# A change to a kernel

A Trainium2 kernel in Tile for eight cores. Each change is traced through the code before it is run; then its result is given, and at the end why.

## The inputs

From the reference program:

~~~python
kernel_name = 'mk_prb_d2_jaxref_r8_cb4391'
~~~

The reference program's inputs, by name, type and shape, before any split over the cores:

~~~text
L0_attn_x: bfloat16 [2, 1024, 128]
L0_attn_ln_w: bfloat16 [128]
L0_attn_ln_b: bfloat16 [128]
L0_attn_qkv_w: bfloat16 [384, 128]
L0_attn_qkv_b: bfloat16 [384]
L0_attn_out_w: bfloat16 [128, 128]
L0_attn_out_b: bfloat16 [128]
L0_ffn_gate_w: bfloat16 [128, 64]
L0_ffn_gate_b: bfloat16 [64]
L0_ffn_w1: bfloat16 [64, 128, 512]
L0_ffn_b1: bfloat16 [64, 512]
L0_ffn_w2: bfloat16 [64, 512, 128]
L0_ffn_b2: bfloat16 [64, 128]
L1_attn_W_rvk: bfloat16 [384, 128]
L1_attn_W_out: bfloat16 [128, 128]
L1_attn_time_decay: bfloat16 [128]
L1_attn_time_first: bfloat16 [128]
L1_ffn_Wg: bfloat16 [128, 8]
L1_ffn_W1: bfloat16 [8, 128, 256]
L1_ffn_b1: bfloat16 [8, 256]
L1_ffn_W2: bfloat16 [8, 256, 128]
L1_ffn_b2: bfloat16 [8, 128]
~~~

## The kernel

This version passes the check below.

~~~python
import numpy as np
import ml_dtypes
import concourse.bass as bass
from concourse import mybir
F32 = mybir.dt.float32
BF = mybir.dt.bfloat16
I32 = mybir.dt.int32
AF = mybir.ActivationFunctionType
OP = mybir.AluOpType
AX = mybir.AxisListType
GROUPS = [list(range(8))]
LN2 = 0.6931471805599453
def input_shard_spec():
    e8 = ("core_a", "core_b", "hbm")
    return {
        "L0_ffn_w1": (e8, None, None),
        "L0_ffn_b1": (e8, None),
        "L0_ffn_w2": (e8, None, None),
        "L0_ffn_b2": (e8, None),
    }
def _consts():
    r = np.arange(128)
    ident = np.eye(128)
    us = (r[:, None] < r[None, :]).astype(np.float32)
    ones = np.ones((128, 128))
    blk8 = (r[:, None] // 8 == r[None, :] // 8).astype(np.float32)
    iota_c = np.ascontiguousarray(np.broadcast_to((np.arange(512) // 8 - 128)[None, :], (128, 512))).astype(ml_dtypes.bfloat16)
    cb = np.concatenate([ident, blk8, us, ones], axis=1).astype(ml_dtypes.bfloat16)
    wt = np.zeros((2, 16, 8, 16, 8), np.float32)
    for b in range(2):
        for s0 in range(16):
            for s1 in range(16):
                if (s0 // 2) ^ (4 * b) < (s1 // 2) ^ (4 * b):
                    for e in range(8):
                        wt[b, s0, e, s1, e] = 1
    wt = wt.reshape(256, 128).astype(ml_dtypes.bfloat16)
    cf = np.zeros((128, 20 + 256), np.float32)
    for s in range(4):
        cf[:, s] = 16 * s + r // 8 - 128
    for e in range(8):
        cf[:, 4 + e] = r % 8 == e
    for v in range(8):
        cf[:, 12 + v] = (r // 8) % 8 == v
    cf[:, 20:] = np.arange(256)[None, :]
    c8 = np.zeros((128, 512 + 1024), np.float32)
    for e in range(8):
        c8[e, 0:512] = np.arange(512) % 8 == e
        c8[e, 512:] = np.arange(1024) // 128 == e
    c8 = c8.astype(ml_dtypes.bfloat16)
    ct = np.zeros((8, 16), np.float32)
    for me in range(8):
        for q in range(8):
            if q // 4 == me // 4 and q < me:
                ct[me, q] = (me - 1 - q) * 256
            else:
                ct[me, 8 + q] = -1.0e30
    return cb, cf, c8, ct, iota_c, wt
def kernel(tc, ins, outs):
    nc = tc.nc
    out = outs[0].rearrange("b n d -> (b n) d")
    xf = ins["L0_attn_x"].rearrange("b n d -> (b n) d")
    V, S, G, T = nc.vector, nc.scalar, nc.gpsimd, nc.tensor
    cb_np, cf_np, c8_np, ct_np, io_np, wt_np = _consts()
    d_cb = nc.inline_tensor(cb_np, "k_cb")
    scr = nc.dram_tensor("k_scr", [128, 2048], BF)
    d_cf = nc.inline_tensor(cf_np, "k_cf")
    d_c8 = nc.inline_tensor(c8_np, "k_c8")
    d_ct = nc.inline_tensor(ct_np, "k_ct")
    d_io = nc.inline_tensor(io_np, "k_io")
    d_wt = nc.inline_tensor(wt_np, "k_wt")
    with tc.sbuf_pool(name="sb", bufs=1) as sb, \
            tc.sbuf_pool(name="wk", bufs=2) as wk, \
            tc.sbuf_pool(name="ep", bufs=3) as ep, \
            tc.psum_pool(name="pS", bufs=2) as pS, \
            tc.psum_pool(name="pO", bufs=1) as pO, \
            tc.psum_pool(name="pM", bufs=3) as pM:
        def st(shape, dt, name):
            return sb.tile(shape, dt, name=name)
        def ps1(shape=(128, 512), dt=F32):
            return pM.tile(list(shape), dt, name="m", tag="m")
        cols = [0.0]
        def MM(o, lhsT, rhs, **kw):
            n = 1
            for d in rhs.shape[1:]:
                n *= d
            cols[0] += n * lhsT.shape[0] / 128.0
            T.matmul(o, lhsT=lhsT, rhs=rhs, **kw)
        def ps2():
            return pS.tile([128, 1024], F32, name="S", tag="S")
        pid = nc.sync.partition_id()
        bat = pid // 4
        xs = st([128, 18, 128], BF, "xs")
        cb = st([128, 512], BF, "cb")
        S.dma_start(out=cb[:], in_=d_cb[:, :])
        qw = st([128, 3, 128], BF, "qw")
        S.dma_start(out=qw[:], in_=ins["L0_attn_qkv_w"].rearrange("(a p) d -> p a d", p=128))
        nc.sync.dma_start(out=xs[:, 0:8, :].rearrange("p (a j) d -> p a (j d)", j=2),
                          in_=xf[bass.ds(bat * 1024, 1024), :].rearrange("(a p j) d -> p a (j d)", p=128, j=2))
        nc.sync.dma_start(out=xs[:, 8:10, :], in_=xf[bass.ds(pid * 256, 256), :].rearrange("(p h) d -> p h d", h=2))
        nc.sync.dma_start(out=xs[:, 10:18, :].rearrange("p (a j) d -> p a (j d)", j=2),
                          in_=xf[bass.ds((1 - bat) * 1024, 1024), :].rearrange("(a p j) d -> p a (j d)", p=128, j=2))
        qbr = st([128, 384], BF, "qbr")
        V.memset(qbr[:], 0.0)
        S.dma_start(out=qbr[0:1, :], in_=ins["L0_attn_qkv_b"][:].unsqueeze(0))
        S.preload_act_table_set("natural_log_exp_and_others")
        lnw = st([128, 2], BF, "lnw")
        gw = st([128, 72], BF, "gw")
        qb = st([128, 1], BF, "qb")
        gbb = st([128, 72], BF, "gbb")
        cf = st([128, 276], F32, "cf")
        with nc.allow_non_contiguous_dma(reason="small parameter vectors"):
            G.dma_start(out=lnw[:, 0:1], in_=ins["L0_attn_ln_w"][:].unsqueeze(1))
            G.dma_start(out=lnw[:, 1:2], in_=ins["L0_attn_ln_b"][:].unsqueeze(1))
            G.dma_start(out=gw[:, 0:64], in_=ins["L0_ffn_gate_w"][:, :])
            G.dma_start(out=cf[:], in_=d_cf[:, :])
            nc.sync.dma_start(out=gw[:, 64:72], in_=ins["L0_ffn_gate_w"][:, bass.ds(pid * 8, 8)])
            nc.sync.dma_start(out=gbb[:, 64:72], in_=ins["L0_ffn_gate_b"][bass.ds(pid * 8, 8)].unsqueeze(0).to_broadcast([128, 8]))
            G.dma_start(out=gbb[:, 0:64], in_=ins["L0_ffn_gate_b"][:].unsqueeze(0).to_broadcast([128, 64]))
            G.dma_start(out=qb[:], in_=ins["L0_attn_qkv_b"][256:384].unsqueeze(1))
        wt = st([128, 128], BF, "wt")
        nc.sync.dma_start(out=wt[:], in_=d_wt[bass.ds(bat * 128, 128), :])
        iota_c = st([128, 512], BF, "iota_c")
        nc.sync.dma_start(out=iota_c[:], in_=d_io[:, :])
        c8 = st([128, 1536], BF, "c8")
        nc.sync.dma_start(out=c8[:], in_=d_c8[:, :])
        w1 = st([128, 8, 512], BF, "w1")
        nc.sync.dma_start(out=w1[:], in_=ins["L0_ffn_w1"].rearrange("e d h -> d e h"))
        w2 = st([128, 8, 4, 128], BF, "w2")
        nc.sync.dma_start(out=w2[:].rearrange("p e t d -> p e (t d)"),
                          in_=ins["L0_ffn_w2"].rearrange("e (p t) d -> p e (t d)", p=128))
        b1 = st([128, 512], BF, "b1")
        b2 = st([128, 128], BF, "b2")
        ow = st([128, 128], BF, "ow")
        nc.sync.dma_start(out=ow[:], in_=ins["L0_attn_out_w"][:, :])
        obb = st([128, 128], BF, "obb")
        nc.sync.dma_start(out=obb[:], in_=ins["L0_attn_out_b"][:].unsqueeze(0).to_broadcast([128, 128]))
        rw = st([128, 3, 128], BF, "rw")
        nc.sync.dma_start(out=rw[:], in_=ins["L1_attn_W_rvk"].rearrange("(a p) d -> p a d", p=128))
        row = st([128, 128], BF, "row")
        nc.sync.dma_start(out=row[:], in_=ins["L1_attn_W_out"][:, :])
        tdf = st([128, 2], BF, "tdf")
        with nc.allow_non_contiguous_dma(reason="small parameter vectors"):
            nc.sync.dma_start(out=tdf[:, 0:1], in_=ins["L1_attn_time_decay"][:].unsqueeze(1))
            nc.sync.dma_start(out=tdf[:, 1:2], in_=ins["L1_attn_time_first"][:].unsqueeze(1))
        wg = st([128, 8], BF, "wg")
        nc.sync.dma_start(out=wg[:], in_=ins["L1_ffn_Wg"][:, :])
        m1 = st([128, 8, 256], BF, "m1")
        nc.sync.dma_start(out=m1[:], in_=ins["L1_ffn_W1"].rearrange("e d h -> d e h"))
        m2 = st([128, 8, 2, 128], BF, "m2")
        nc.sync.dma_start(out=m2[:].rearrange("p e t d -> p e (t d)"),
                          in_=ins["L1_ffn_W2"].rearrange("e (p t) d -> p e (t d)", p=128))
        mb1 = st([128, 256], BF, "mb1")
        mb2 = st([128, 1024], BF, "mb2")
        ct = st([128, 16], F32, "ct")
        nc.sync.dma_start(out=ct[:], in_=d_ct[bass.ds(pid, 1), :].to_broadcast([128, 16]))
        ident = cb[:, 0:128]
        blk8 = cb[:, 128:256]
        us = cb[:, 256:384]
        ones = cb[:, 384:512]
        ind_e = c8[:, 0:512]
        sel8 = c8[:, 512:1536]
        epsc = st([128, 4], F32, "epsc")
        G.memset(epsc[:, 0:1], 1e-5)
        G.memset(epsc[:, 1:2], 1e-10)
        G.memset(epsc[:, 2:3], 8 * LN2)
        G.memset(epsc[:, 3:4], 1.0)
        zw = st([128, 1], BF, "zw")
        V.memset(zw[:], 0.0)
        def keep(o):
            MM(o[:, 0:256], lhsT=zw[:, 0:1].to_broadcast([128, 128]), rhs=ident[:, 0:1].to_broadcast([128, 256]), start=False, stop=False, skip_group_check=True)
        v32 = st([128, 8, 16, 32], BF, "v32")
        V.memset(v32[:], 0.0)
        V.memset(v32[:, :, :, 8:9], 1.0)
        def warm(n):
            t = ps1()
            for _ in range(n):
                T.matmul(t[:], lhsT=zw[:, 0:1].to_broadcast([128, 128]), rhs=zw[:, 0:1].to_broadcast([128, 512]), start=True, stop=True, skip_group_check=True)
        def stats(x_ap, n, name):
            s6 = st([128, n, 6], F32, name + "6")
            for i in range(n):
                V.bn_stats(s6[:, i, :], x_ap[:, i, :])
            mean = st([128, n], F32, name + "m")
            dm = st([128, n], F32, name + "d")
            v = st([128, n], F32, name + "v")
            V.tensor_tensor(dm[:], s6[:, :, 1], s6[:, :, 4], op=OP.subtract)
            V.tensor_tensor(mean[:], s6[:, :, 1], s6[:, :, 4], op=OP.add)
            V.tensor_tensor(v[:], s6[:, :, 2], s6[:, :, 5], op=OP.add)
            V.scalar_tensor_tensor(dm[:], dm[:], 32.0, dm[:], op0=OP.mult, op1=OP.mult)
            V.tensor_tensor(v[:], v[:], dm[:], op=OP.add)
            V.tensor_scalar(mean[:], mean[:], 0.5, None, op0=OP.mult)
            return mean, v
        def rstd(v, n, name, scale=1.0 / 128, eps=0):
            t = st([128, n], F32, name + "l")
            r = st([128, n], F32, name + "r")
            S.activation(t[:], v[:], AF.Ln, bias=epsc[:, eps:eps + 1], scale=scale)
            S.activation(r[:], t[:], AF.Exp, scale=-0.5)
            return r
        man = tc.manual_schedule(engines={mybir.EngineType.PE, mybir.EngineType.Activation, mybir.EngineType.DVE})
        man.__enter__()
        warm(5)
        pw = ps1([128, 1024], BF)
        for a in range(3):
            T.transpose(pw[:, a * 128:(a + 1) * 128], qw[:, a, :], ident)
        wqT = st([128, 3, 128], BF, "wqT")
        S.copy(wqT[:].rearrange("p a b -> p (a b)"), pw[:, 0:384])
        lnwf = st([128, 2], F32, "lnwf")
        V.tensor_copy(lnwf[:], lnw[:])
        slot = list(range(8)) + list(range(10, 18))
        xT = st([128, 16, 128], BF, "xT")
        s6a = st([128, 10, 6], F32, "s6a")
        am = st([128, 10], F32, "am")
        av = st([128, 10], F32, "av")
        ad = st([128, 10], F32, "ad")
        al = st([128, 10], F32, "al")
        ar = st([128, 10], F32, "ar")
        r1 = st([128, 10], F32, "r1")
        def bn10(lo, hi):
            for i in range(lo, hi):
                V.bn_stats(s6a[:, i, :], xs[:, (i + 8) % 10, :])
        def stats10(lo, hi):
            z = slice(lo, hi)
            V.tensor_tensor(ad[:, z], s6a[:, z, 1], s6a[:, z, 4], op=OP.subtract)
            V.tensor_tensor(av[:, z], s6a[:, z, 2], s6a[:, z, 5], op=OP.add)
            V.scalar_tensor_tensor(ad[:, z], ad[:, z], 32.0, ad[:, z], op0=OP.mult, op1=OP.mult)
            V.tensor_tensor(av[:, z], av[:, z], ad[:, z], op=OP.add)
            V.tensor_tensor(am[:, z], s6a[:, z, 1], s6a[:, z, 4], op=OP.add)
            V.tensor_scalar(am[:, z], am[:, z], 0.5, None, op0=OP.mult)
        def rs10(lo, hi):
            z = slice(lo, hi)
            S.activation(al[:, z], av[:, z], AF.Ln, bias=epsc[:, 1:2], scale=(1 + 1e-5) / 128)
            S.activation(ar[:, z], al[:, z], AF.Exp, scale=-0.5)
        s6b = st([128, 8, 6], F32, "s6b")
        sm2 = st([128, 8], F32, "sm2")
        sv2 = st([128, 8], F32, "sv2")
        sd2 = st([128, 8], F32, "sd2")
        rl = st([128, 8], F32, "rl")
        r1b = st([128, 8], F32, "r1b")
        def bn8(lo, hi):
            for i in range(lo, hi):
                V.bn_stats(s6b[:, i, :], xs[:, 10 + i, :])
        def stats8():
            V.tensor_tensor(sd2[:], s6b[:, :, 1], s6b[:, :, 4], op=OP.subtract)
            V.tensor_tensor(sv2[:], s6b[:, :, 2], s6b[:, :, 5], op=OP.add)
            V.scalar_tensor_tensor(sd2[:], sd2[:], 32.0, sd2[:], op0=OP.mult, op1=OP.mult)
            V.tensor_tensor(sv2[:], sv2[:], sd2[:], op=OP.add)
            V.tensor_tensor(sm2[:], s6b[:, :, 1], s6b[:, :, 4], op=OP.add)
            V.tensor_scalar(sm2[:], sm2[:], 0.5, None, op0=OP.mult)
        xn2 = st([128, 10, 128], BF, "xn2")
        hT = st([128, 1280], BF, "hT")
        def h_t(lo, n, act):
            pt = pO.tile([128, 1024], BF, name="hq", tag="O") if n == 2 and lo >= 6 else ps1([128, 1024], BF)
            for i in range(n):
                T.transpose(pt[:, i * 128:(i + 1) * 128], xn2[:, lo + i, :], ident)
            if act:
                S.activation(hT[:, lo * 128:(lo + n) * 128], pt[:, 0:n * 128], AF.Identity, bias=lnwf[:, 1:2], scale=lnwf[:, 0:1])
            else:
                V.tensor_scalar(hT[:, lo * 128:(lo + n) * 128], pt[:, 0:n * 128], lnwf[:, 0:1], lnwf[:, 1:2], op0=OP.mult, op1=OP.add)
        def qk_bias(w, n, two):
            if two:
                t = ps2()
                u, ss = t[:, 0:n], t[:, 512:512 + n]
            elif n == 256:
                t = ps1()
                u, ss = t[:, 0:n], t[:, 256:256 + n]
            else:
                u, ss = ps1()[:], ps1()[:]
            T.matmul(u, lhsT=qbr[:, w * 128:(w + 1) * 128], rhs=ones[:, 0:1].to_broadcast([128, n]), start=True, stop=False)
            return u, ss
        def qk_norm(dst, w, src, n, name, uss):
            u, ss = uss
            T.matmul(u, lhsT=wqT[:, w, :], rhs=src, start=False, stop=True)
            yield
            sq = st([128, n], BF, name + "sq")
            S.activation(sq[:], u, AF.Square)
            yield
            T.matmul(ss, lhsT=blk8, rhs=sq[:], start=True, stop=True)
            lg = st([128, n], F32, name + "lg")
            S.activation(lg[:], ss, AF.Ln, scale=65536.0)
            rn = st([128, n], F32, name + "rn")
            S.activation(rn[:], lg[:], AF.Exp, scale=-0.5, bias=epsc[:, 2:3])
            V.scalar_tensor_tensor(dst, rn[:], 1e12, u, op0=OP.min, op1=OP.mult)
            yield
        qT = st([128, 256], BF, "qT")
        kT = st([128, 1024], BF, "kT")
        qm = st([128, 2, 8, 128], BF, "qm")
        lgt = st([128, 16, 72], F32, "lgt")
        t8 = st([128, 16, 8], F32, "t8")
        lps = {}
        def logits(i0):
            pl = lps[i0] = ps1()
            for i in range(4):
                MM(pl[:, i * 72:(i + 1) * 72], lhsT=xT[:, i0 + i, :], rhs=gch[:], start=True, stop=False)
                MM(pl[:, i * 72:(i + 1) * 72], lhsT=xT[:, i0 + i, :], rhs=gcl[:], start=False, stop=True)
        def lgraw(i0):
            S.copy(lgt[:, i0:i0 + 4, :].rearrange("p i e -> p (i e)"), lps[i0][:, 0:288])
        def r_all():
            S.activation(al[:], av[:], AF.Ln, bias=epsc[:, 0:1], scale=1.0 / 128)
            S.activation(r1[:], al[:], AF.Exp, scale=-0.5)
        def x_mm(k):
            pt = ps1([128, 1024], BF)
            for i in range(8):
                T.transpose(pt[:, i * 128:(i + 1) * 128], xs[:, slot[8 * k + i], :], ident)
            return pt
        def x_cp(pt, k, q, n):
            S.copy(xT[:, 8 * k + q:8 * k + q + n, :].rearrange("p a b -> p (a b)"), pt[:, q * 128:(q + n) * 128])
        def v_proj(k):
            pv = ps1()
            for i in range(4):
                T.matmul(pv[:, i * 128:(i + 1) * 128], lhsT=hT[:, (4 * k + i) * 128:(4 * k + i + 1) * 128], rhs=wqT[:, 2, :], start=True, stop=True)
            V.tensor_copy(v32[:, 4 * k:4 * k + 4, :, 0:8], pv[:].rearrange("p (i h d) -> p i h d", i=4, d=8))
        fz = [pO.tile([128, 512], F32, name="fz", tag="O")]
        def fill(n):
            for _ in range(n):
                T.matmul(fz[0][:, 0:128], lhsT=zw[:, 0:1].to_broadcast([128, 128]), rhs=zw[:, 0:1].to_broadcast([128, 128]), start=True, stop=True, skip_group_check=True)
        fill(3)
        p0 = x_mm(0)
        x_cp(p0, 0, 0, 8)
        bn10(0, 4)
        stats10(0, 4)
        rs10(0, 4)
        bq = qk_bias(0, 256, True)
        bk = qk_bias(1, 256, True)
        pg = ps1()
        T.matmul(pg[:, 0:72], lhsT=ones, rhs=gw[:], start=True, stop=True)
        gc = st([128, 72], F32, "gc")
        gch = st([128, 72], BF, "gch")
        gcl = st([128, 72], BF, "gcl")
        def xn2_v(p):
            i = (p + 8) % 10
            V.tensor_scalar(xn2[:, i, :], xs[:, i, :], am[:, p:p + 1], ar[:, p:p + 1], op0=OP.subtract, op1=OP.mult)
        V.scalar_tensor_tensor(gc[:], pg[:, 0:72], -1.0 / 128, gw[:], op0=OP.mult, op1=OP.add)
        V.tensor_copy(gch[:], gc[:])
        V.tensor_tensor(gcl[:], gc[:], gch[:], op=OP.subtract)
        bn10(4, 6)
        for p in range(4):
            xn2_v(p)
        p1 = x_mm(1)
        x_cp(p1, 1, 0, 4)
        fill(3)
        logits(0)
        fill(2)
        h_t(8, 2, True)
        bn10(6, 8)
        h_t(0, 2, False)
        lgraw(0)
        x_cp(p1, 1, 4, 4)
        fz[0] = pO.tile([128, 512], F32, name="fz", tag="O")
        fill(2)
        gq = qk_norm(qT[:], 0, hT[:, 1024:1280], 256, "q", bq)
        gk = qk_norm(kT[:, 0:256], 1, hT[:, 0:256], 256, "k0", bk)
        next(gq)
        next(gk)
        next(gq)
        next(gk)
        bn10(8, 10)
        stats10(4, 10)
        logits(4)
        logits(8)
        fill(3)
        bn8(0, 2)
        rs10(4, 10)
        lgraw(4)
        for p in range(4, 8):
            xn2_v(p)
        next(gq)
        for v in range(4):
            V.tensor_scalar(qm[:, :, v, :], qT[:].rearrange("p (h t) -> p h t", h=2), cf[:, 12 + v:13 + v], 0.0, op0=OP.mult, op1=OP.add)
        for v in range(4, 8):
            G.tensor_scalar(qm[:, :, v, :], qT[:].rearrange("p (h t) -> p h t", h=2), cf[:, 12 + v:13 + v], 0.0, op0=OP.mult, op1=OP.add)
        next(gk)
        h_t(2, 4, False)
        kb = qk_bias(1, 512, False)
        lgraw(8)
        r_all()
        bn8(2, 4)
        fill(4)
        def second_keys():
            g = qk_norm(kT[:, 256:768], 1, hT[:, 256:768], 512, "k1", kb)
            next(g)
            next(g)
            for p in (8, 9):
                xn2_v(p)
            h_t(6, 2, False)
            v_proj(0)
            bn8(4, 8)
            yield
            stats8()
            next(g)
            yield
            v_proj(1)
            logits(12)
            S.activation(rl[:], sv2[:], AF.Ln, bias=epsc[:, 0:1], scale=1.0 / 128)
            S.activation(r1b[:], rl[:], AF.Exp, scale=-0.5)
            route_a()
            yield
            lgraw(12)
            g = qk_norm(kT[:, 768:1024], 1, hT[:, 768:1024], 256, "k2", qk_bias(1, 256, False))
            next(g)
            next(g)
            route_b()
            yield
            next(steps)
            next(g)
            for i in range(16):
                G.tensor_scalar(xn[:, i, :], xs[:, slot[i], :], sr[:, i:i + 1], nmr[:, i:i + 1], op0=OP.mult, op1=OP.add)
            S.activation(wd[:], tdf[:, 0:1], AF.Exp)
            G.tensor_scalar(wd[:], wd[:], -1.0, 0.0, op0=OP.mult, op1=OP.add)
            G.tensor_copy(uf[:], tdf[:, 1:2])
            yield
        sr = st([128, 16], F32, "sr")
        nmr = st([128, 16], F32, "nmr")
        xn = st([128, 16, 128], BF, "xn")
        gbf = st([128, 72], F32, "gbf")
        wT = st([128, 5, 128], BF, "wT")
        owT, roT = wT[:, 0, :], wT[:, 4, :]
        obF = st([128, 128], F32, "obF")
        base = st([128, 2, 128], F32, "base")
        wd = st([128, 1], F32, "wd")
        uf = st([128, 1], F32, "uf")
        tw = st([128, 256], F32, "tw")
        wB = st([128, 256], F32, "wB")
        def scale_max(E, i0, r_):
            E.tensor_tensor(lgt[:, i0:i0 + 8, :], lgt[:, i0:i0 + 8, :], r_.unsqueeze(2).to_broadcast([128, 8, 72]), op=OP.mult)
            E.tensor_tensor(lgt[:, i0:i0 + 8, :], lgt[:, i0:i0 + 8, :], gbf[:].unsqueeze(1).to_broadcast([128, 8, 72]), op=OP.add)
            for i in range(i0, i0 + 8):
                V.max(t8[:, i, :], lgt[:, i, 0:64])
        def route_a():
            G.tensor_copy(gbf[:], gbb[:])
            G.tensor_copy(sr[:, 0:8], r1[:, 2:10])
            scale_max(G, 0, sr[:, 0:8])
        def route_b():
            G.tensor_copy(sr[:, 8:16], r1b[:])
            scale_max(V, 8, r1b[:])
            G.tensor_tensor(nmr[:, 0:8], am[:, 2:10], r1[:, 2:10], op=OP.mult)
            G.tensor_tensor(nmr[:, 8:16], sm2[:], r1b[:], op=OP.mult)
            for z in (slice(0, 8), slice(8, 16)):
                G.tensor_scalar(nmr[:, z], nmr[:, z], -1.0, 0.0, op0=OP.mult, op1=OP.add)
            G.memset(b1[:], 0.0)
            nc.sync.dma_start(out=b1[0:8, :], in_=ins["L0_ffn_b1"][:, :])
            G.memset(b2[:], 0.0)
            nc.sync.dma_start(out=b2[0:8, :], in_=ins["L0_ffn_b2"][:, :])
            G.memset(mb1[:], 0.0)
            nc.sync.dma_start(out=mb1[0:8, :], in_=ins["L1_ffn_b1"][:, :])
            G.memset(mb2[:], 0.0)
            nc.sync.dma_start(out=mb2[0:1, :], in_=ins["L1_ffn_b2"].rearrange("e d -> (e d)").unsqueeze(0))
        def consts2():
            pw2 = ps1([128, 1024], BF)
            T.transpose(pw2[:, 0:128], ow[:], ident)
            for a in range(3):
                T.transpose(pw2[:, (1 + a) * 128:(2 + a) * 128], rw[:, a, :], ident)
            T.transpose(pw2[:, 512:640], row[:], ident)
            V.tensor_copy(wT[:].rearrange("p a b -> p (a b)"), pw2[:, 0:640])
            yield
            po = ps1()
            T.matmul(po[:, 0:128], lhsT=qb[:, 0:1].to_broadcast([128, 128]), rhs=owT, start=True, stop=True)
            V.tensor_tensor(obF[:], po[:, 0:128], obb[:], op=OP.add)
            for h in range(2):
                V.tensor_scalar(base[:, h, :], xs[:, 8 + h, :], am[:, h:h + 1], r1[:, h:h + 1], op0=OP.subtract, op1=OP.mult)
            V.tensor_tensor(base[:], base[:], xs[:, 8:10, :], op=OP.add)
            V.tensor_tensor(base[:], base[:], obF[:].unsqueeze(1).to_broadcast([128, 2, 128]), op=OP.add)
            V.tensor_scalar(tw[:], cf[:, 20:276], wd[:, 0:1], None, op0=OP.mult)
            V.tensor_scalar(wB[:], cf[:, 20:276], 0.0, wd[:, 0:1], op0=OP.mult, op1=OP.add)
        rcv = st([128, 8, 256], BF, "rcv")
        def moe():
            mk = st([128, 16, 8], BF, "mk")
            V.tensor_tensor(mk[:], lgt[:, :, 64:72], t8[:, :, 2:3].to_broadcast([128, 16, 8]), op=OP.is_ge)
            eg = st([128, 16, 11], F32, "eg")
            G.tensor_tensor(eg[:, :, 0:8], lgt[:, :, 64:72], t8[:, :, 0:1].to_broadcast([128, 16, 8]), op=OP.subtract)
            G.tensor_tensor(eg[:, :, 8:11], t8[:, :, 0:3], t8[:, :, 0:1].to_broadcast([128, 16, 3]), op=OP.subtract)
            yield 0
            mkp = mk[:].rearrange("p (k j) e -> p k j e", j=2)
            pt_ = ps1()
            MM(pt_[:, 0:128], lhsT=mk[:].rearrange("p i e -> p (i e)"), rhs=ones, start=True, stop=True)
            totB = st([128, 128], BF, "totB")
            V.tensor_copy(totB[:], pt_[:, 0:128])
            pp = ps1()
            pp4 = pp[:, 0:128].rearrange("p (k j e) -> p k j e", j=2, e=8)
            for j in range(2):
                MM(pp4, lhsT=us, rhs=mkp[:, :, j:j + 1, :].to_broadcast([128, 8, 2, 8]), start=(j == 0), stop=False, skip_group_check=True)
            MM(pp4[:, :, 1, :], lhsT=ident, rhs=mkp[:, :, 0, :], start=False, stop=False, skip_group_check=True)
            yield 0
            MM(pp[:, 0:128], lhsT=totB[:], rhs=wt[:], start=False, stop=True, skip_group_check=True)
            posm = st([128, 2, 8, 8], BF, "posm")
            for j in range(2):
                V.scalar_tensor_tensor(posm[:, j, :, :], mkp[:, :, j, :], -128.0, pp4[:, :, j, :], op0=OP.mult, op1=OP.add)
            P = st([128, 2, 8, 64, 8], BF, "P")
            it3 = iota_c[:].rearrange("p (c e) -> p c e", e=8)
            def pbuild(eng, j, k0, n):
                eng.tensor_tensor(P[:, j, k0:k0 + n, :, :], posm[:, j, k0:k0 + n, :].unsqueeze(2).to_broadcast([128, n, 64, 8]),
                                  it3.unsqueeze(1).to_broadcast([128, n, 64, 8]), op=OP.is_equal)
            for k0 in range(2):
                for j in range(2):
                    pbuild(V, j, k0, 1)
            posx = st([128, 2, 8, 8], BF, "posx")
            for j in range(2):
                V.scalar_tensor_tensor(posx[:, j, :, :].rearrange("p e k -> p k e"), mkp[:, :, j, :], -128.0, pp4[:, :, j, :], op0=OP.mult, op1=OP.add)
            def spread():
                ppt = ps1([128, 1024], BF)
                for j in range(2):
                    T.transpose(ppt[0:64, j * 128:(j + 1) * 128], posx[:, j, :, :].rearrange("p e k -> p (e k)"), ident)
                posT = st([64, 128, 2], BF, "posT")
                V.tensor_copy(posT[:].rearrange("q p j -> q j p"), ppt[0:64, 0:256].rearrange("q (j p) -> q j p", j=2))
                nc.sync.dma_start(out=scr[:, :].rearrange("(c e) (k t) -> (e k) c t", e=8, k=8),
                                  in_=posT[:].rearrange("q p j -> q (p j)").unsqueeze(1).to_broadcast([64, 16, 256]))
                for hb in range(2):
                    src0 = bat * 4 if hb == 0 else (1 - bat) * 4
                    nc.sync.dma_start(out=PB[:, 4 * hb:4 * hb + 4, :].rearrange("p k t -> p (k t)"), in_=scr[:, bass.ds(src0 * 256, 1024)])
                for j in range(2):
                    pbuild(V, j, 5, 3)
            PB = st([128, 8, 256], BF, "PB")
            yield 0
            c2 = consts2()
            pb = ps1()
            order = [(k, j) for k in range(8) for j in range(2)]
            for i, (k, j) in enumerate(order):
                MM(pb[:], lhsT=xn[:, 2 * k + j, :], rhs=P[:, j, k, :, :].rearrange("p c e -> p (c e)"), start=(i == 0), stop=(i == 15))
                if i == 7:
                    S.activation(eg[:], eg[:], AF.Exp)
                    gd = st([128, 16], F32, "gd")
                    V.tensor_reduce(gd[:], eg[:, :, 8:11], axis=AX.X, op=OP.add)
                    gdr = st([128, 16], F32, "gdr")
                    V.reciprocal(gdr[:], gd[:])
                    gt = st([128, 16, 8], BF, "gt")
                    G.tensor_tensor(eg[:, :, 0:8], eg[:, :, 0:8], gdr[:].unsqueeze(2).to_broadcast([128, 16, 8]), op=OP.mult)
                    G.tensor_tensor(gt[:], eg[:, :, 0:8], mk[:], op=OP.mult)
                if i == 1:
                    for b in range(2):
                        pbuild(V, b, 2, 3)
                if i == 3:
                    spread()
                if i in (9, 11, 13):
                    next(c2, None)
                if i % 2 == 1:
                    yield 0
            bufT = st([128, 64, 8], BF, "bufT")
            V.tensor_copy(bufT[:].rearrange("p c e -> p (c e)"), pb[:])
            PT = st([128, 4, 2048], BF, "PT")
            for s in range(4):
                V.tensor_scalar(PT[:, s, :], PB[:].rearrange("p k t -> p (k t)"), cf[:, s:s + 1], None, op0=OP.is_equal)
            yield 0
            hTs = st([128, 4, 64, 8], BF, "hTs")
            phs = []
            def ffn1(ht):
                ph = ps1()
                MM(ph[:], lhsT=b1[:, ht::4], rhs=ind_e, start=True, stop=False, skip_group_check=True)
                for e in range(8):
                    MM(ph[:, e::8], lhsT=w1[:, e, ht::4], rhs=bufT[:, :, e], start=False, stop=(e == 7), skip_group_check=True)
                phs.append(ph)
            def gelu(ht):
                S.activation(hTs[:, ht, :, :].rearrange("p c e -> p (c e)"), phs[ht][:], AF.Gelu)
            for ht in range(3):
                ffn1(ht)
                yield 0
            for ht in range(3):
                gelu(ht)
            pgs = ps2()
            for s in range(4):
                for i, (k, j) in enumerate(order):
                    MM(pgs[:, s * 8:(s + 1) * 8], lhsT=P[:, j, k, s * 16:(s + 1) * 16, :].rearrange("p c e -> p (c e)"),
                             rhs=gt[:, 2 * k + j, :], start=(i == 0), stop=(i == 15))
            gsm = st([128, 4, 8], F32, "gsm")
            V.tensor_tensor(gsm[:], pgs[:, 0:32].rearrange("p (s e) -> p s e", e=8), cf[:, 4:12].unsqueeze(1).to_broadcast([128, 4, 8]), op=OP.mult)
            gsl = st([128, 4], F32, "gsl")
            V.tensor_reduce(gsl[:], gsm[:], axis=AX.X, op=OP.add)
            ffn1(3)
            gelu(3)
            S.preload_act_table_set("natural_log_exp_and_others")
            for _ in range(2):
                keep(obuf[max(obuf)])
            py = ps1()
            MM(py[:], lhsT=b2[:], rhs=ind_e, start=True, stop=False, skip_group_check=True)
            for ht in range(4):
                for e in range(8):
                    MM(py[:, e::8], lhsT=w2[:, e, ht, :], rhs=hTs[:, ht, :, e], start=False, stop=(e == 7 and ht == 3), skip_group_check=True)
            yT = st([128, 512], BF, "yT")
            V.tensor_copy(yT[:], py[:])
            yield 0
            pyt = ps1([128, 1024], BF)
            for s in range(4):
                T.transpose(pyt[:, s * 128:(s + 1) * 128], yT[:, s * 128:(s + 1) * 128], ident)
            y = st([128, 4, 128], BF, "y")
            for s in range(4):
                V.tensor_scalar(y[:, s, :], pyt[:, s * 128:(s + 1) * 128], gsl[:, s:s + 1], None, op0=OP.mult)
            yield 0
            snd = st([128, 8, 256], BF, "snd")
            for k in range(4):
                pc = ps1()
                for i in range(4):
                    ti = 4 * k + i
                    for s in range(4):
                        MM(pc[:, i * 128:(i + 1) * 128], lhsT=PT[:, s, (ti // 2) * 256 + ti % 2:(ti // 2) * 256 + 256:2],
                                 rhs=y[:, s, :], start=(s == 0), stop=(s == 3))
                    if i % 2 == 1:
                        yield 0
                V.tensor_copy(snd[:, 2 * k:2 * k + 2, :].rearrange("p c f -> p (c f)"), pc[:])
            with tc.collective(replica_groups=GROUPS, shared_outs=[rcv[:]], sems=1) as cc:
                (sem,) = cc.sems
                n = cc.remote_dma_broadcast_einops(rcv[:], snd[:], remote_sem=sem, rearrange="R p S f -> S p R f")
                cc.wait_inc(sem, n, acquire=[rcv[:]])
        Pf = st([128, 257], F32, "Pf")
        Af = st([128, 257], F32, "Af")
        Bf = st([128, 257], F32, "Bf")
        G.memset(Pf[:, 0:1], -1.0e38)
        G.memset(Af[:, 0:1], 0.0)
        G.memset(Bf[:, 0:1], 0.0)
        M0 = st([128, 256], F32, "M0")
        N0 = st([128, 256], F32, "N0")
        D0 = st([128, 256], F32, "D0")
        SG = st([128, 256], F32, "SG")
        MR = st([128, 256], F32, "MR")
        x1m = st([128, 2, 128], F32, "x1m")
        xb = st([128, 2, 128], F32, "xb")
        def tposes(pq, oh, ol, gs):
            for g in gs:
                MM(pq[:, g * 128:(g + 1) * 128], lhsT=oh[:, g * 128:(g + 1) * 128], rhs=ident, start=True, stop=False)
                MM(pq[:, g * 128:(g + 1) * 128], lhsT=ol[:, g * 128:(g + 1) * 128], rhs=ident, start=False, stop=True)
        rsum = []
        def sum_received():
            px = pO.tile([128, 512], F32, name="px", tag="O")
            for r in range(8):
                T.matmul(px[:, 0:256], lhsT=ident, rhs=rcv[:, r, :], start=(r == 0), stop=(r == 7))
            rsum.append(px)
        def finish_attention(half):
            oh = wk.tile([128, 512], BF, name="oh")
            ol = wk.tile([128, 512], BF, name="ol")
            if half == 0:
                of = st([128, 512], F32, "of")
                S.copy(of[:], obuf[0][:])
                yield
                G.tensor_copy(oh[:], of[:])
                G.tensor_tensor(ol[:], of[:], oh[:], op=OP.subtract)
                yield
                pq = ps1()
                tposes(pq, oh, ol, range(4))
            else:
                def grp(t, gp):
                    return t[:].rearrange("p (a b t) -> p a b t", a=2, b=2)[:, :, gp, :]
                V.tensor_copy(grp(oh, 0), grp(obuf[1], 0))
                V.tensor_tensor(grp(ol, 0), grp(obuf[1], 0), grp(oh, 0), op=OP.subtract)
                yield
                pq = ps1()
                tposes(pq, oh, ol, (0, 2))
                yield
                V.tensor_copy(grp(oh, 1), grp(obuf[1], 1))
                V.tensor_tensor(grp(ol, 1), grp(obuf[1], 1), grp(oh, 1), op=OP.subtract)
                fill(2)
                tposes(pq, oh, ol, (1, 3))
                fill(3)
            O3 = pq[:].rearrange("p (h d) -> p h d", d=32)
            rd = wk.tile([128, 16], F32, name="rd")
            V.reciprocal(rd[:], O3[:, :, 8])
            on = wk.tile([128, 128], BF, name="on")
            V.tensor_tensor(on[:].rearrange("p (h d) -> p h d", d=8), O3[:, :, 0:8], rd[:].unsqueeze(2).to_broadcast([128, 16, 8]), op=OP.mult)
            ok = wk.tile([128, 16], F32, name="ok")
            V.tensor_scalar(ok[:], O3[:, :, 8], 1e-20, None, op0=OP.is_ge)
            V.scalar_tensor_tensor(okm[:, half * 16:half * 16 + 16], O3[:, :, 8], 1e20, ok[:], op0=OP.is_le, op1=OP.mult)
            yield
            if half:
                project(on, half, ok_count)
                sum_received()
                fill(24)
            else:
                onT = project_t(on)
                yield
                project_o(onT, half)
            yield
        okm = st([128, 32], BF, "okm")
        oki = st([1, 1], I32, "oki")
        pok = []
        def ok_count():
            pok.append(ps1())
            T.matmul(pok[0][0:1, 0:32], lhsT=ones[:, 0:1], rhs=okm[:], start=True, stop=True)
        def project_t(on, between=None):
            pt = ps1([128, 1024], BF)
            T.transpose(pt[:, 0:128], on[:], ident)
            if between:
                between()
            onT = wk.tile([128, 128], BF, name="onT")
            V.tensor_copy(onT[:], pt[:, 0:128])
            if between:
                with nc.allow_low_precision(reason="a count up to 4096 is exact"):
                    V.tensor_reduce(oki[:], pok[0][0:1, 0:32], axis=AX.X, op=OP.add)
            return onT
        def project_o(onT, half):
            px = ps1()
            MM(px[:, 0:128], lhsT=onT[:], rhs=owT, start=True, stop=True)
            V.tensor_tensor(xb[:, half, :], px[:, 0:128], base[:, half, :], op=OP.add)
        def project(on, half, between=None):
            project_o(project_t(on, between), half)
        def true_max_attention():
            onA = [xn2[:, h, :] for h in range(2)]
            with tc.For_i(0, 8) as v:
                for half in range(2):
                    qd = xn2[:, 2 + half, :]
                    V.tensor_copy(qd, qm[:, half, bass.ds(v, 1), :].rearrange("p o t -> p (o t)"))
                    for gi in range(2):
                        s_ = ps2()
                        for c in range(2):
                            T.matmul(s_[:, c * 512:(c + 1) * 512], lhsT=qd[64 * gi:64 * gi + 64, :],
                                     rhs=kT[64 * gi:64 * gi + 64, c * 512:(c + 1) * 512], start=True, stop=True)
                        mx = wk.tile([128, 1], F32, name="mx")
                        V.tensor_reduce(mx[:], s_[:], axis=AX.X, op=OP.max)
                        V.tensor_scalar(mx[:], mx[:], -float(8 ** 0.5), None, op0=OP.mult)
                        ex = ep.tile([128, 1024], BF, name="E", tag="E")
                        S.activation(ex[:], s_[:], AF.Exp, bias=mx[:, 0:1], scale=float(8 ** 0.5))
                        pt = ps1([128, 1024], BF)
                        for j in range(8):
                            T.transpose(pt[:, j * 128:(j + 1) * 128], ex[:, j * 128:(j + 1) * 128], ident)
                        eT = ep.tile([128, 1024], BF, name="ET", tag="E")
                        V.tensor_copy(eT[:], pt[:])
                        po = ps1()
                        for j in range(8):
                            T.matmul(po[:, 0:9], lhsT=eT[:, j * 128:(j + 1) * 128],
                                     rhs=v32[:, j, bass.ds(v + 8 * gi, 1), 0:9].rearrange("p o d -> p (o d)"), start=(j == 0), stop=(j == 7))
                        rz = wk.tile([128, 1], F32, name="rz")
                        V.reciprocal(rz[:], po[:, 8:9])
                        V.tensor_scalar(onA[half][:, bass.ds(v * 8 + 64 * gi, 8)], po[:, 0:8], rz[:, 0:1], None, op0=OP.mult)
            for half in range(2):
                project(onA[half], half)
        units = [(half, 2 * jj + j, gp) for half in range(2) for jj in range(4) for gp in range(2) for j in range(2)]
        stile, etile = {}, {}
        def a_s(u):
            half, j, gp = units[u]
            s_ = ps2()
            for gi in range(2):
                MM(s_[:, gi * 512:(gi + 1) * 512], lhsT=kT[64 * gi:64 * gi + 64, j * 128:(j + 1) * 128],
                   rhs=qm[64 * gi:64 * gi + 64, half, 4 * gp:4 * gp + 4, :].rearrange("p v t -> p (v t)"), start=True, stop=True)
            stile[u] = s_
        def a_exp(u):
            e_ = ep.tile([128, 2, 4, 128], BF, name="E", tag="E")
            S.activation(e_[:].rearrange("p g v t -> p (g v t)"), stile[u][:], AF.Exp, scale=float(8 ** 0.5))
            etile[u] = e_
        def a_pv(u):
            half, j, gp = units[u]
            if u % 16 == 0:
                obuf[half] = pO.tile([128, 512], F32, name="O", tag="O")
            for gi in range(2):
                g = 2 * gi + gp
                cols[0] += 128
                for v in range(4):
                    T.matmul(obuf[half][32 * v:32 * v + 32, g * 128:(g + 1) * 128], lhsT=v32[:, j, 4 * g + v, :], rhs=etile[u][:, gi, v, :],
                        start=(j == 0 and g == 0), stop=(j == 7), skip_group_check=True)
        obuf = {}
        steps = moe()
        fin1 = finish_attention(1)
        sk = second_keys()
        fin0 = finish_attention(0)
        hold, live = 0, True
        a_s(0)
        for u in range(32):
            cols[0] = 0.0
            a_exp(u)
            late = False
            if u < 31 and not late:
                a_s(u + 1)
            next(sk, None)
            def pvs():
                if u == 18:
                    a_pv(16)
                if u > 0 and u != 17:
                    a_pv(u - 1)
                if late:
                    a_s(u + 1)
            if not late:
                pvs()
            if u < 7:
                pass
            elif live and hold == 0:
                try:
                    hold = next(steps)
                except StopIteration:
                    live = False
            else:
                hold = max(0, hold - 1)
            if u in (17, 18, 24, 26, 27, 28):
                next(fin0, None)
            if u == 30:
                next(fin1)
            if u == 31:
                for _ in steps:
                    pass
            if u > 0 and u != 17 and u != 31:
                goal = (1100 if u < 6 else 1050) - late * 1280
                while cols[0] < goal:
                    keep(obuf[max(obuf)])
            if late:
                pvs()
        a_pv(31)
        fz[0] = ps2()
        next(fin1)
        for _ in steps:
            pass
        for _ in fin1:
            pass
        px = rsum[0]
        x1 = st([128, 2, 128], F32, "x1")
        mv = st([128, 2, 2], F32, "mv")
        s6 = st([128, 2, 6], F32, "s6")
        rs = st([128, 2], F32, "rs")
        xh = st([128, 2, 128], BF, "xh")
        xw = st([128, 2, 128], F32, "xw")
        nm = st([128, 2], F32, "nm")
        def norm1():
            V.tensor_tensor(x1[:].rearrange("p h d -> p (h d)"), px[:, 0:256], xb[:].rearrange("p h d -> p (h d)"), op=OP.add)
            for h in range(2):
                V.bn_stats(s6[:, h, :], x1[:, h, :])
            for h in range(2):
                V.bn_aggr(mv[:, h, :], s6[:, h, :])
            S.activation(rs[:], mv[:, :, 1], AF.Ln, bias=epsc[:, 0:1])
            S.activation(rs[:], rs[:], AF.Exp, scale=-0.5)
            for h in range(2):
                V.tensor_scalar(xh[:, h, :], x1[:, h, :], mv[:, h, 0:1], rs[:, h:h + 1], op0=OP.subtract, op1=OP.mult)
            V.scalar_tensor_tensor(nm[:], mv[:, :, 0], -1.0, rs[:], op0=OP.mult, op1=OP.mult)
        norm1()
        man.__exit__(None, None, None)
        n_ok = nc.values_load(oki[0:1, 0:1], min_val=0, max_val=4096)
        with tc.If(n_ok < 4096):
            true_max_attention()
            norm1()
        man2 = tc.manual_schedule(engines={mybir.EngineType.PE, mybir.EngineType.Activation, mybir.EngineType.DVE})
        man2.__enter__()
        pt = ps1([128, 1024], BF)
        for h in range(2):
            T.transpose(pt[:, h * 128:(h + 1) * 128], xh[:, h, :], ident)
        xnT = st([128, 256], BF, "xnT")
        V.tensor_copy(xnT[:].rearrange("c (p h) -> c h p", h=2), pt[:, 0:256].rearrange("c (h p) -> c h p", h=2))
        for h in range(2):
            G.tensor_scalar(xw[:, h, :], x1[:, h, :], rs[:, h:h + 1], nm[:, h:h + 1], op0=OP.mult, op1=OP.add)
        xl = st([128, 2, 128], BF, "xl")
        G.tensor_tensor(xl[:], xw[:], xh[:], op=OP.subtract)
        kvr = ps2()
        k_, v_, r_ = kvr[:, 0:256], kvr[:, 512:768], kvr[:, 768:1024]
        T.matmul(k_, lhsT=wT[:, 3, :], rhs=xnT[:], start=True, stop=True)
        T.matmul(r_, lhsT=wT[:, 1, :], rhs=xnT[:], start=True, stop=True)
        T.matmul(v_, lhsT=wT[:, 2, :], rhs=xnT[:], start=True, stop=True)
        hm = st([128, 2, 8, 256], BF, "hm")
        pzs = []
        def zmm(i):
            q, t = i // 2, i % 2
            pz = ps1()
            T.matmul(pz[:], lhsT=mb1[:, t::2], rhs=sel8.rearrange("k (e t) -> k e t", e=8)[:, 2 * q:2 * q + 2, 0:1].to_broadcast([128, 2, 256]), start=True, stop=False, skip_group_check=True)
            for e in range(2):
                T.matmul(pz[:, e * 256:(e + 1) * 256], lhsT=m1[:, 2 * q + e, t::2], rhs=xnT[:], start=False, stop=(e == 1), skip_group_check=True)
            pzs.append(pz)
        def zrelu(i, dve=False):
            q, t = i // 2, i % 2
            dst = hm[:, t, 2 * q:2 * q + 2, :].rearrange("p e t -> p (e t)")
            if dve:
                V.tensor_scalar(dst, pzs[i][:], 0.0, None, op0=OP.max)
            else:
                S.activation(dst, pzs[i][:], AF.Relu)
        ea = st([128, 4, 256], F32, "ea")
        ee = st([128, 4, 256], F32, "ee")
        ev = st([128, 2, 256], F32, "ev")
        cs = st([128, 3], F32, "cs")
        sa = st([128, 256], F32, "sa")
        V.tensor_tensor_scan(Pf[:, 1:257], wB[:], k_, Pf[:, 0:1], op0=OP.add, op1=OP.max)
        for i in range(3):
            zmm(i)
        zrelu(0)
        G.tensor_copy(cs[:, 0:1], Pf[:, 256:257])
        V.tensor_tensor(ea[:, 1, :], k_, Pf[:, 1:257], op=OP.subtract)
        S.activation(ee[:, 1, :], ea[:, 1, :], AF.Exp)
        V.scalar_tensor_tensor(ea[:, 0, :], Pf[:, 0:256], wd[:, 0:1], Pf[:, 1:257], op0=OP.add, op1=OP.subtract)
        S.activation(ee[:, 0, :], ea[:, 0, :], AF.Exp)
        zrelu(1)
        V.scalar_tensor_tensor(M0[:], k_, uf[:, 0:1], Pf[:, 0:256], op0=OP.add, op1=OP.max)
        zmm(3)
        V.tensor_tensor(ev[:, 0, :], ee[:, 1, :], v_, op=OP.mult)
        V.tensor_tensor_scan(Bf[:, 1:257], ee[:, 0, :], ee[:, 1, :], Bf[:, 0:1], op0=OP.mult, op1=OP.add)
        G.tensor_copy(cs[:, 2:3], Bf[:, 256:257])
        V.tensor_tensor_scan(Af[:, 1:257], ee[:, 0, :], ev[:, 0, :], Af[:, 0:1], op0=OP.mult, op1=OP.add)
        V.tensor_copy(cs[:, 1:2], Af[:, 256:257])
        ca = st([128, 8, 3], F32, "ca")
        with tc.collective(replica_groups=GROUPS, shared_outs=[ca[:]], sems=1) as cc:
            (sem,) = cc.sems
            n = cc.remote_dma_broadcast_einops(ca[:], cs[:], remote_sem=sem, repeat="R p f -> S p R f")
            cc.wait_inc(sem, n, acquire=[ca[:]])
        V.scalar_tensor_tensor(ea[:, 3, :], k_, uf[:, 0:1], M0[:], op0=OP.add, op1=OP.subtract)
        G.tensor_tensor(ea[:, 2, :], Pf[:, 0:256], M0[:], op=OP.subtract)
        TM = st([128, 256], F32, "TM")
        G.tensor_tensor(TM[:], tw[:], M0[:], op=OP.subtract)
        ptl = pO.tile([128, 1024], BF, name="ptl", tag="O")
        for h in range(2):
            T.transpose(ptl[:, h * 128:(h + 1) * 128], xl[:, h, :], ident)
        xlT = st([128, 256], BF, "xlT")
        zrelu(2)
        zmm(4)
        S.copy(xlT[:], ptl[:, 0:256])
        zrelu(3)
        zmm(5)
        zrelu(4)
        zmm(6)
        zrelu(5)
        plg = pO.tile([128, 512], F32, name="plg", tag="O")
        for h in range(2):
            T.matmul(plg[:, 8 * h:8 * h + 8], lhsT=xnT[:, h::2], rhs=wg[:], start=True, stop=False)
            T.matmul(plg[:, 8 * h:8 * h + 8], lhsT=xlT[:, 128 * h:128 * h + 128], rhs=wg[:], start=False, stop=True)
        lg = st([128, 2, 8], F32, "lg")
        g8 = st([128, 2, 8], F32, "g8")
        ge = st([128, 2, 8], F32, "ge")
        gs = st([128, 2], F32, "gs")
        gk = st([128, 2, 8], F32, "gk")
        S.activation(ee[:, 3, :], ea[:, 3, :], AF.Exp)
        V.tensor_copy(lg[:].rearrange("p h e -> p (h e)"), plg[:, 0:16])
        for h in range(2):
            V.max(g8[:, h, :], lg[:, h, :])
        V.tensor_tensor(ge[:], lg[:], g8[:, :, 0:1].to_broadcast([128, 2, 8]), op=OP.subtract)
        S.activation(ge[:], ge[:], AF.Exp)
        S.activation(ee[:, 2, :], ea[:, 2, :], AF.Exp)
        zrelu(6)
        zmm(7)
        V.tensor_tensor(gk[:], lg[:], g8[:, :, 1:2].to_broadcast([128, 2, 8]), op=OP.is_ge)
        V.tensor_tensor(ev[:, 1, :], ee[:, 3, :], v_, op=OP.mult)
        V.tensor_reduce(gs[:], ge[:], axis=AX.X, op=OP.add)
        V.reciprocal(gs[:], gs[:])
        V.tensor_tensor(gk[:], gk[:], gs[:].unsqueeze(2).to_broadcast([128, 2, 8]), op=OP.mult)
        V.tensor_tensor(ge[:], ge[:], gk[:], op=OP.mult)
        G.tensor_tensor(D0[:], ee[:, 2, :], Bf[:, 0:256], op=OP.mult)
        G.tensor_tensor(D0[:], D0[:], ee[:, 3, :], op=OP.add)
        V.tensor_tensor(N0[:], ee[:, 2, :], Af[:, 0:256], op=OP.mult)
        V.tensor_tensor(N0[:], N0[:], ev[:, 1, :], op=OP.add)
        def second(q, h):
            pm = ps1()
            T.matmul(pm[:], lhsT=ones, rhs=mb2[:, q * 512:(q + 1) * 512], start=True, stop=False, skip_group_check=True)
            for e in range(4):
                for t in range(2):
                    T.matmul(pm[:, e * 128:(e + 1) * 128], lhsT=hm[:, t, 4 * q + e, h::2], rhs=m2[:, 4 * q + e, t, :],
                             start=False, stop=(e == 3 and t == 1), skip_group_check=True)
            pms[q, h] = pm
        pms, prods = {}, {}
        def acc(q, h):
            pr = st([128, 4, 128], BF, "pr%d%d" % (q, h))
            V.tensor_tensor(pr[:], pms[q, h][:].rearrange("p (e d) -> p e d", d=128),
                            ge[:, h, 4 * q:4 * q + 4].unsqueeze(2).to_broadcast([128, 4, 128]), op=OP.mult)
            prods[q, h] = pr
        def acc_s(q, h):
            pr = st([128, 4, 128], BF, "pr%d%d" % (q, h))
            for e in range(4):
                S.activation(pr[:, e, :], pms[q, h][:, e * 128:(e + 1) * 128], AF.Copy, scale=ge[:, h, 4 * q + e:4 * q + e + 1])
            prods[q, h] = pr
        def summ(q, h):
            for e in range(4):
                T.matmul(pf[:, h * 512:h * 512 + 128], lhsT=ident, rhs=prods[q, h][:, e, :], start=(q == 0 and e == 0), stop=False)
        pf = ps2()
        second(0, 0)
        zrelu(7)
        S.activation(sa[:], r_, AF.Abs)
        S.activation(SG[:], sa[:], AF.Exp, scale=-1.0)
        S.activation(SG[:], SG[:], AF.Ln, bias=epsc[:, 3:4])
        second(0, 1)
        nw = st([128, 8], F32, "nw")
        G.tensor_scalar(nw[:], ct[:, 0:8], wd[:, 0:1], 0.0, op0=OP.mult, op1=OP.add)
        G.tensor_tensor(nw[:], nw[:], ct[:, 8:16], op=OP.add)
        cl = st([128, 8], F32, "cl")
        V.tensor_tensor(cl[:], ca[:, :, 0], nw[:], op=OP.add)
        cp = st([128, 1], F32, "cp")
        V.tensor_reduce(cp[:], cl[:], axis=AX.X, op=OP.max)
        fa = st([128, 256], F32, "fa")
        V.tensor_scalar(fa[:], TM[:], cp[:, 0:1], 60.0, op0=OP.add, op1=OP.min)
        V.tensor_scalar(cl[:], cl[:], cp[:, 0:1], None, op0=OP.subtract)
        fe = st([128, 256], F32, "fe")
        S.activation(fe[:], fa[:], AF.Exp)
        S.activation(cl[:], cl[:], AF.Exp)
        acc_s(0, 0)
        V.scalar_tensor_tensor(MR[:], r_, 0.0, SG[:], op0=OP.min, op1=OP.subtract)
        cw = st([128, 2, 8], F32, "cw")
        V.tensor_tensor(cw[:], ca[:, :, 1:3].rearrange("p r f -> p f r"), cl[:].unsqueeze(1).to_broadcast([128, 2, 8]), op=OP.mult)
        cab = st([128, 2], F32, "cab")
        V.tensor_reduce(cab[:], cw[:], axis=AX.X, op=OP.add)
        V.scalar_tensor_tensor(D0[:], fe[:], cab[:, 1:2], D0[:], op0=OP.mult, op1=OP.add)
        S.activation(D0[:], D0[:], AF.Ln)
        V.scalar_tensor_tensor(N0[:], fe[:], cab[:, 0:1], N0[:], op0=OP.mult, op1=OP.add)
        second(1, 0)
        V.tensor_tensor(D0[:], MR[:], D0[:], op=OP.subtract)
        S.activation(D0[:], D0[:], AF.Exp)
        acc(0, 1)
        second(1, 1)
        acc_s(1, 0)
        summ(0, 0)
        yw = st([128, 256], BF, "yw")
        V.tensor_tensor(yw[:], N0[:], D0[:], op=OP.mult)
        summ(0, 1)
        summ(1, 0)
        acc(1, 1)
        summ(1, 1)
        x2 = st([128, 256], BF, "x2")
        for h in range(2):
            T.matmul(pf[:, h * 512:h * 512 + 128], lhsT=yw[:, h::2], rhs=roT, start=False, stop=True)
        V.tensor_tensor(x2[:].rearrange("p (h d) -> p h d", h=2), pf[:].rearrange("p (h d) -> p h d", h=2)[:, :, 0:128], x1[:], op=OP.add)
        man2.__exit__(None, None, None)
        ev_ = st([128, 8, 256], BF, "every")
        with tc.collective(replica_groups=GROUPS, shared_outs=[ev_[:]], sems=1) as cc:
            (sem,) = cc.sems
            n = cc.remote_dma_broadcast_einops(ev_[:], x2[:], remote_sem=sem, repeat="R p f -> S p R f")
            cc.wait_inc(sem, n, acquire=[ev_[:]])
        nc.sync.dma_start(out=out.rearrange("(r p h) d -> p r (h d)", h=2, p=128), in_=ev_[:])
~~~

## The check

Each version is built for the chip and then run in the instruction-level simulator with its race detector on. The run must end, and the outputs must be finite and agree with the reference within bounds. A version can fail by a data race, a semaphore race, a deadlock, NaN or inf, wrong values, a read of memory that it has not written, or a refusal by the build. The simulator fills memory that was never written with NaN and refuses most reads of bytes that still belong to an earlier tile. Tile gives a tile its slot at its first write; tiles of one tag take their slots in the order in which the code first writes them, while other ready work may be reordered; a deadlock over slots is found when the kernel is built.

## Change 1, to the kernel above

~~~diff
--- before.py
+++ after.py
@@ -658,7 +658,7 @@
             if half:
                 project(on, half, ok_count)
                 sum_received()
-                fill(24)
+                fill(34)
             else:
                 onT = project_t(on)
                 yield
@@ -822,6 +822,7 @@
         pt = ps1([128, 1024], BF)
         for h in range(2):
             T.transpose(pt[:, h * 128:(h + 1) * 128], xh[:, h, :], ident)
+        fill(6)
         xnT = st([128, 256], BF, "xnT")
         V.tensor_copy(xnT[:].rearrange("c (p h) -> c h p", h=2), pt[:, 0:256].rearrange("c (h p) -> c h p", h=2))
         for h in range(2):
~~~

### Trace

1. Hunk by hunk.
 - Hunk 1: in `finish_attention(1)`, after `sum_received()`, `fill(24)` becomes `fill(34)`. It adds ten PE matmuls into `fz[0][:, 0:128]`, operands from `zw`.
 - Hunk 2: after `man2.__enter__()`, between the two transposes of `xh` and the copy into `xnT`, `fill(6)` adds six matmuls into the same `fz[0]`.
 - No semaphore, shape or new name is added. The PSUM tag touched is whichever one `fz[0]` has at those points.

2. Which tile is `fz[0]`? The name is rebound three times: `pO` tag "O" at first, "O" again before the q/k norms, then `fz[0] = ps2()` after `a_pv(31)`. `ps2()` is `pS`, tag "S", two slots of [128, 1024] F32, 4 KiB per partition or two banks. Both hunks run after that line, and no later line rebinds the name. The tile is first written by `fill(2)` in `finish_attention(1)`, so both hunks write an existing tile.

3. Are the operands legal and initialised? `fill` uses `zw[:, 0:1].to_broadcast(...)`, and `V.memset(zw[:], 0.0)` writes it near the top. Output is 128 fp32 columns, 512 bytes, within one bank, with `start=True, stop=True`. The Trainium skill's PSUM page says such a matmul clears the written bits of that 2 KiB bank only. The tile owns its banks whole, so no open group of another tile shares them: `px` is in `pO`, `pt` in `pM`. Nothing reads `fz[0]`, so values cannot change.

4. Hunk 1 ordering. The PE stream is `px` matmuls r = 0..7, then 34 fills. The TensorE page states that matmuls start and complete in program order, which orders the fills' overwrites. The first fill already held the slot at `fill(2)`, so fills 25 to 34 need none. No tile of tag S is requested between, since the `moe` generator's `pgs` came earlier. Closed.

5. Hunk 2 lengthens the tile's life. Before, `fz[0]` died ahead of `tc.If`; now its last access is after it. Does anything inside the `If` need both S slots? `true_max_attention` writes `s_ = ps2()` four times per trip (half 0/1, gi 0/1). With fz in one slot, one remains. First: `s_` is written by two matmuls, read by `tensor_reduce` and `S.activation(ex[:], s_[:], ...)`, then dead. Second: it waits for that activation. The third, fourth and later trips do the same. The activation needs `mx` and an E slot (three exist, `ex` and `eT` die within the step), neither dependent on the next `s_`. One slot suffices.

6. That holds only if a slot is taken from whatever is free, not by strict rotation. Under rotation the second `s_` would need fz's slot, whose release comes after the `If`: deadlock. Test with `pM`, three slots: `pb` is written from i = 0 to 15 in `moe`; meanwhile `spread()` at i = 3 takes `ppt`, `next(c2)` at i = 9 takes `pw2`, at i = 11 takes `po`. Rotation would give `po` the slot of `pb`, while `pb` still has matmuls 12 to 15 behind it on the manually ordered PE; that would be a cycle. That version builds and passes, so slots come from the free ones, and `s_` reuses the other slot.

7. After the `If`: PE order is transposes, six fills, then `kvr` matmuls. The fills write a slot already held and wait on nothing but PE's own earlier writes. `kvr = ps2()` takes the other slot, whose last users (`a_s(31)`, or the `s_` tiles) are read out. `pf = ps2()` is written later by `summ(0, 0)`. It can take fz's slot, released after the sixth fill, well ahead on PE. The count is two slots for two live tiles. Closed.

8. Does `pt` suffer? Its transposes come before the fills and `V.tensor_copy(xnT...)` reads it. The fills touch a different bank, so VectorE reading `pt` while PE fills is not a collision under the PSUM page's bank × quadrant rule. On the taken branch the fills also stay off `px`, which `norm1` reads.

9. Weighing. The riskiest new access is `fill(6)` on a tile held across the `If` and its loop. It is closed by one-slot sufficiency of `s_` and the free-slot evidence from `pb`/`po`. The remaining doubt is how the builder carries a live PSUM tile through a conditional loop; no printed line shows a fault. Forecast: the version builds and gives the same outputs.

Verdict before the run: it passes the check (chance of passing: 90 in 100).

### Result

The version deadlocked.

~~~text
concourse.bass_interp.DeadlockException: Deadlock detected!
Tile S_1439 (needed by I-1425, BassTileConditionalBlock from kernel.py::817) is waiting for a slot of tag 'S' (without tag= or offset=, a tile's tag is its name) of pool 'pS' (bufs=2); only 1 of that tag's slots is held (by S_1316), but this control-flow block can't start until as many are free as its body uses.
If the tiles on a line above must be live at the same time, raise bufs= for their tag or give some of them another tag.
Core 0, ins I-1591, InstMatmult from kernel.py::824 deadlocked waiting for instruction I-1585, InstTensorScalarPtr from kernel.py::812 to complete in instruction I-1591
Core 0, ins I-1591, InstMatmult from kernel.py::824 deadlocked waiting for instruction I-1576, InstMatmult from kernel.py::87 to start in instruction I-1591
Core 0, ins I-1592, InstMatmult from kernel.py::824 deadlocked waiting for instruction I-1586, InstTensorScalarPtr from kernel.py::812 to complete in instruction I-1592
Core 0, ins I-1592, InstMatmult from kernel.py::824 deadlocked waiting for instruction I-1576, InstMatmult from kernel.py::87 to start in instruction I-1592
Core 0, ins I-1592, InstMatmult from kernel.py::824 deadlocked waiting for instruction I-1591, InstMatmult from kernel.py::824 to start in instruction I-1592
Core 0, ins I-1593, InstMatmult from kernel.py::314 deadlocked waiting for instruction I-1592, InstMatmult from kernel.py::824 to start in instruction I-1593
Core 0, ins I-1594, InstMatmult from kernel.py::314 deadlocked waiting for instruction I-1593, InstMatmult from kernel.py::314 to start in instruction I-1594
Core 0, ins I-1595, InstMatmult from kernel.py::314 deadlocked waiting for instruction I-1594, InstMatmult from kernel.py::314 to start in instruction I-1595
Core 0, ins I-1597, InstMatmult from kernel.py::314 deadlocked waiting for instruction I-1596, InstMatmult f
~~~

## Trying a fix

The message says that the conditional block I-1425 (`kernel.py::817`) needs S_1439 of tag S, while S_1316 holds one of the two slots, and that the block starts only when as many slots are free as its body uses. `fz[0] = ps2()` after `a_pv(31)` is the last rebinding, so S_1316 is likely that tile. The body calls `s_ = ps2()` and, by the message, must count both slots. The added `fill(6)` is behind the block and writes the old `fz[0]`, so the slot is released only after the block, which itself waits for that slot. The ten extra fills before the block play no part. A repair can end the old tile before the `If`; a fresh `ps2()` just ahead of `fill(6)` does so and keeps all six fills. The printed list is cut after I-1597.

~~~diff
--- before.py
+++ after.py
@@ -823,4 +823,5 @@
         for h in range(2):
             T.transpose(pt[:, h * 128:(h + 1) * 128], xh[:, h, :], ident)
+        fz[0] = ps2()
         fill(6)
         xnT = st([128, 256], BF, "xnT")
~~~

The old tile now ends with the 34 fills, as it ended with 24 in the passing kernel, so both S slots are free for the block. Behind it the new tile and `kvr` take the two slots, and `pf` takes the new tile's slot once the six fills are done, far earlier on PE. No reader sees the fills. The remaining risk is some further effect of a tag S tile written first after the block, which seems small. Chance of passing: 94 in 100.

The patched version passed the check.

The run confirms that ending the old tile before the `If` removes the deadlock, with `fill(34)` and all six later fills kept. With one slot of the tag free the block could not start, and with both free it could, so its body counts as using two. The patched version was not run on a chip. The patch cures the fault for the check and gives up nothing of the change but the shared target tile. A `pO` tile of tag "O" may be another place for the fills, since `px` is last read by `norm1`; that was not run.

## Why change 1 failed

The deciding rule is in the message: a control-flow block "can't start until as many are free as its body uses". It counts slots at the block's entry. Before the change, `fill(24)` was the last use of `fz[0]` and lay ahead of `tc.If(n_ok < 4096)`, so the block found both slots of the tag free.

On a chip. The build stops while the instructions are being ordered, so no program exists and nothing reaches a chip.

The trace in hindsight. Step 5 went wrong. It asked the right question, "Does anything inside the `If` need both S slots?", and answered "One slot suffices", assuming that the body's tiles take slots one at a time while the block runs. The message states the admission rule; the printed code does not. What the code did show is that `s_ = ps2()` is written four times per trip against two slots, and that the change would make `fz[0]` hold one of them across the block.

Step 6 tested only rotation against free slots, using `pb` in straight-line code; that says nothing about a conditional block, so its conclusion that "`s_` reuses the other slot" does not follow and is false here. Step 7's two-tile count looks only after the `If`, at whose entry the version was already stuck. Step 9 named the right access and left a doubt about a tile carried through the conditional, yet forecast a pass at 90 in 100. Steps 3, 4 and 8, on operands, the added fills of `fill(34)` and bank separation, hold; the patched version keeps those fills and passes.

To carry over. When an edit moves a pool tile's last use past a `tc.If` or another control-flow block, count that tag's slots held at the block's entry by tiles that the body does not use, and compare what remains with the number of slots that the body uses, not with what its tiles need one after another.
